# A change to a kernel

A Trainium2 kernel in raw Bass. Each change is traced through the code before it is run; then its result is given, and at the end why.

## The inputs

The reference program's inputs, by name, type and shape:

~~~text
L0_attn_x: float32 [8, 512, 128]
L0_attn_kernel: float32 [3, 16, 128, 64]
L0_attn_WO: float32 [1, 1024, 128]
L0_ffn_W_r: float32 [128, 128]
L0_ffn_W_k: float32 [128, 128]
L0_ffn_W_v: float32 [128, 128]
L0_ffn_mu_r: float32 [128]
L0_ffn_mu_k: float32 [128]
L1_attn_Wq: float32 [256, 128]
L1_attn_Wk: float32 [256, 128]
L1_attn_Wv: float32 [128, 128]
L1_attn_Wo: float32 [128, 128]
L1_attn_gamma: float32 [16]
L1_attn_beta: float32 [16]
L1_ffn_router_w: float32 [8, 128]
L1_ffn_w1: float32 [8, 128, 512]
L1_ffn_b1: float32 [8, 512]
L1_ffn_w2: float32 [8, 512, 128]
L1_ffn_b2: float32 [8, 128]
~~~

## The kernel

This version passes the check below. Parts that the changes do not touch are left out, as marked.

~~~python
import concourse.bass as bass
from concourse import mybir
from contextlib import ExitStack
F32 = mybir.dt.float32
F32R = mybir.dt.float32r
ALU = mybir.AluOpType
ACT = mybir.ActivationFunctionType
AX = mybir.AxisListType
P = 128
B, S, D = 8, 512, 128
TILES = S // P
NT = B * TILES
H, DH = 16, 64
PAIRS = H // 2
# ... lines 15 to 21 left out
E, HID = 8, 512
HT = HID // P
# ... lines 24 to 26 left out
AHEAD = 1
# ... lines 28 to 34 left out
def split_lo(nc, lo, src, hi):
    return nc.vector.tensor_tensor(lo, src, hi.bitcast(F32), ALU.subtract)
def product(nc, out, w, x, start=True, stop=True):
    (wh, wl), (xh, xl) = w, x
    nc.tensor.matmul(out, wl, xh, start=start, stop=False)
    nc.tensor.matmul(out, wh, xh, start=False, stop=False)
    return nc.tensor.matmul(out, wh, xl, start=False, stop=stop)
def prob_d2_kernel(nc, x, kern, wo0, w_r, w_k, w_v, mu_r, mu_k, wq1, wk1, wv1, wo1, gamma, beta,
# ... lines 43 to 45 left out
    with ctx:
# ... lines 47 to 54 left out
        ident = sb("ident", [P, P])
# ... lines 56 to 63 left out
        B1_T = sb("B1_T", [P, (E + 1) * HT])
# ... lines 65 to 75 left out
        MH = sb1("MH", [P, 2, PAIRS, P], F32R)
        ML = sb1("ML", [P, 2, PAIRS, P], F32R)
        WVH = sb1("WVH", [P, H * DH], F32R)
        WVL = sb1("WVL", [P, H * DH], F32R)
        WO = sb1("WO", [P, PAIRS, D])
        WR_T = sb1("WR_T", [P, 3, P])
        def batch(b):
            return XH[:, bass.ds(b * S, S)], XL[:, bass.ds(b * S, S)]
        PS = ctx.enter_context(nc.psum_tensor("PS", [P, 8, 512], F32))
        with ExitStack() as st:
            def tb(name, shape, dt=F32):
                return st.enter_context(nc.sbuf_tensor(name, shape, dt))
# ... lines 88 to 90 left out
            WQT = tb("WQT", [P, PAIRS, P])
            WKT = tb("WKT", [P, PAIRS, P])
# ... lines 93 to 97 left out
            RAWB1 = tb("RAWB1", [E * HT, P])
# ... lines 99 to 106 left out
            with nc.Block() as block:
# ... lines 108 to 114 left out
                def _(sp):
# ... lines 116 to 120 left out
                    wo_v = wo0[0].rearrange("(d j s) m -> s d j m", j=PAIRS, s=2)
                    for s in range(2):
                        load(WO[DH * s:DH * (s + 1), :, :], wo_v[s])
                    for k, w in enumerate((w_r, w_k, w_v, wv1, wo1)):
# ... lines 125 to 132 left out
                    for k, w in enumerate((gamma, beta)):
# ... lines 134 to 138 left out
                def _(pool):
                    link = Links(pool, g_links)
                    link(nc.gpsimd.memset(ident[:], 0.0))
                    link(nc.gpsimd.affine_select(out=ident[:], in_=ident[:], compare_op=ALU.not_equal, fill=1.0,
# ... lines 143 to 157 left out
                    nc.gpsimd.tensor_tensor(centre[:], ident[:], block_mean[:], ALU.subtract).then_inc(consts, 1)
                @block.tensor
                def _(pe):
                    pe.wait_ge(consts, 1)
                    pe.wait_ge(loaded, LOADS)
                    for k in range(3):
                        nc.tensor.transpose(PS[:, 0, k * P:(k + 1) * P], RAW[:, k, :], ident[:])
                    for k in range(2):
                        nc.tensor.transpose(PS[:, 1, k * P:(k + 1) * P], RAW[:, 3 + k, :], ident[:])
                    nc.tensor.transpose(PS[:, 1, 256:256 + E], RAWR[:], ident[0:E, 0:E])
                    nc.tensor.transpose(PS[:, 1, 288:288 + E * HT], RAWB1[:], ident[0:E * HT, 0:E * HT])
                    nc.tensor.transpose(PS[:, 1, 352:352 + E], RAWB2[:], ident[0:E, 0:E])
                    for f in range(2 * FT):
                        nc.tensor.matmul(PS[:, 2, f * P:(f + 1) * P], RAW1[:, f, :], centre[:], start=True, stop=True)
                    for w, bank in ((WQS, 3), (WKS, 5)):
                        for j in range(PAIRS):
                            last = nc.tensor.transpose(PS[:, bank + j // 4, (j % 4) * P:(j % 4 + 1) * P],
                                                       w[:, 2 * j:2 * j + 2, :].rearrange("p s d -> p (s d)"), ident[:])
                    last.then_inc(transposed, 1)
                    pe.wait_ge(copied, 2)
                    for s in range(2):
                        for j in range(PAIRS):
# ... lines 180 to 184 left out
                def _(dve):
# ... lines 186 to 194 left out
                    link(nc.vector.tensor_copy(WVH[:], WVS[:]))
                    split_lo(nc, WVL[:], WVS[:], WVH[:])
# ... lines 197 to 202 left out
                    nc.vector.memset(B1_T[:, E * HT:], 0.0)
                    nc.vector.memset(B2_T[:, E:], 0.0)
                    nc.vector.tensor_copy(B1_T[:, 0:E * HT], PS[:, 1, 288:288 + E * HT])
# ... lines 206 to 212 left out
                    m = PS[:, 0:4, :].rearrange("p a n -> p (a n)").rearrange("p (s j n) -> p s j n", s=2, j=PAIRS)
# ... lines 214 to 232 left out
        def layernorm_stage(tag, with_router):
            with ExitStack() as st:
                def tb(name, shape, dt=F32):
                    return st.enter_context(nc.sbuf_tensor(name + tag, shape, dt))
                def tsem(name):
                    return st.enter_context(nc.semaphore(name + tag))
# ... lines 239 to 243 left out
                normed, turned, stored, kept, logits, shifted, expd = map(
                    tsem, ("normed", "turned", "stored", "kept", "logits", "shifted", "expd"))
                with nc.Block() as block:
# ... lines 247 to 259 left out
                    def _(pe):
                        with pe.Fori(0, B // 2) as b0_half:
                            for p in range(2):
                                b = 2 * b0_half + p
                                pe.wait_ge(normed, b + 1)
                                for t in range(TILES):
                                    last = nc.tensor.transpose(PS[:, p, t * P:(t + 1) * P], XS[:, p, t, :], ident[:])
# ... lines 267 to 276 left out
                    def _(dve):
# ... lines 278 to 283 left out
                        with dve.Fori(0, B // 2) as b0_half:
                            for p in range(2):
                                b = 2 * b0_half + p
                                if with_router:
                                    dve.wait_ge(logits, b0_half * 2 + AHEAD)
# ... lines 289 to 291 left out
                                                                   MEAN[:, bass.ds(tok, 1)], RSTD[:, bass.ds(tok, 1)],
                                                                   ALU.subtract, ALU.mult)
                                last.then_inc(normed, 1)
                            for p in range(2):
                                b = 2 * b0_half + p
                                inner = Links(dve, v_links, before + b)
                                dve.wait_ge(kept, b + 1)
                                hi, lo = batch(b)
                                inner(nc.vector.tensor_copy(hi, XT[:, p, :]))
                                split_lo(nc, lo, XT[:, p, :], hi)
                        if with_router:
                            link.n = before + B
                            dve.wait_ge(logits, B + AHEAD)
                            lg = PS[:, 2, 0:NT * E].rearrange("p (t e) -> p t e", e=E)
                            wide = LX[:].unsqueeze(2).broadcast_to([P, NT, E])
                            link(nc.vector.tensor_reduce(LX[:], lg, AX.X, ALU.max))
                            nc.vector.tensor_tensor(LG[:], lg, wide, ALU.subtract).then_inc(shifted, 1)
                            dve.wait_ge(expd, 1)
                            link(nc.vector.tensor_reduce(LX[:], LG[:], AX.X, ALU.add))
                            link(nc.vector.reciprocal(LX[:], LX[:]))
                            for b in range(B):
                                nc.vector.tensor_tensor(SC[:, :, b * E:(b + 1) * E], LG[:, b * TILES:(b + 1) * TILES, :],
                                                        LX[:, b * TILES:(b + 1) * TILES].unsqueeze(2).broadcast_to([P, TILES, E]),
                                                        ALU.mult)
                    if with_router:
                        @block.sync
                        def _(sp):
                            sp.sem_inc(logits, AHEAD)
        layernorm_stage("1", False)
        with ExitStack() as st:
            def tb(name, shape, dt=F32):
                return st.enter_context(nc.sbuf_tensor(name, shape, dt))
            def tsem(name):
                return st.enter_context(nc.semaphore(name))
            GH = tb("GH", [P, 2, 2, S], F32R)
# ... lines 327 to 333 stand in the diff
            RSUM = tb("RSUM", [P, 2, 2])
            RINV = tb("RINV", [P, 2, 2])
            s_ready = tsem("s_ready")
            max_ready = tsem("max_ready")
            exp_ready = tsem("exp_ready")
            inv_ready = tsem("inv_ready")
            p_ready = tsem("p_ready")
            t_ready = tsem("t_ready")
            ta_copied = tsem("ta_copied")
            tb_copied = tsem("tb_copied")
            ga_ready = tsem("ga_ready")
# ... lines 345 to 352 stand in the diff
            o_copied = tsem("o_copied")
            wo_ready = tsem("wo_ready")
            added = tsem("added")
            zeros = tsem("zeros")
            gh_ready = tsem("gh_ready")
            norm_begun = tsem("norm_begun")
            with nc.Block() as block:
                @block.tensor
                def _(pe):
                    def scores(n, par, i, b):
                        if i == 0:
                            pe.wait_ge(ga_copied, n + 1)
                            pe.wait_ge(gb_copied, n + 1)
                        for s in range(2):
                            last = product(nc, PS[:, 2 * (i % 2) + s, :],
                                           (GH[:, par, s, i * P:(i + 1) * P], GL[:, par, s, i * P:(i + 1) * P]), batch(b))
                        last.then_inc(s_ready, 1)
                    def project_a(n, pair, b):
# ... lines 371 to 384 stand in the diff
                        pe.wait_ge(ta_copied, c + 1 + AHEAD)
                        pe.wait_ge(tb_copied, c + 1 + AHEAD)
                        for s in range(2):
                            for t in range(TILES):
                                last = nc.tensor.transpose(PS[:, 4 + s, t * P:(t + 1) * P], PR[:, par, s, t * P:(t + 1) * P],
                                                           ident[:])
                        last.then_inc(t_ready, 1)
                    def outputs(n, par, tiles):
                        if tiles[0] == 0:
                            pe.wait_ge(ta_copied, 4 * n + 5 + AHEAD)
                            pe.wait_ge(tb_copied, 4 * n + 5 + AHEAD)
                            pe.wait_ge(v_copied, n + 1 + AHEAD)
                        for t in tiles:
                            for s in range(2):
                                last = nc.tensor.matmul(PS[DH * s:DH * (s + 1), 7, :], V[:, par, t, DH * s:DH * (s + 1)],
                                                        PT[:, par, s, t, :], start=(t == 0), stop=(t == TILES - 1),
                                                        skip_group_check=True)
                        if tiles[-1] == TILES - 1:
                            last.then_inc(o_ready, 1)
                    def project_out(n, pair):
                        pe.wait_ge(o_copied, n + 2)
                        nc.tensor.matmul(PS[:, 6, :], WO[:, pair, :], OT[:], start=True, stop=True).then_inc(wo_ready, 1)
# ... lines 407 to 415 stand in the diff
                            par, nxt = h % 2, (h + 1) % PAIRS
                            nb = b + (h + 1) // PAIRS
# ... lines 418 to 428 stand in the diff
                            scores(n, par, 2, b)
# ... lines 430 to 438 stand in the diff
                    pe.wait_ge(v_copied, n + 1 + AHEAD)
                    outputs(n - 1, 1, range(TILES))
                    pe.wait_ge(added, n + AHEAD)
                    project_out(n - 1, PAIRS - 1)
                @block.vector
                def _(dve):
                    def row_max(c, par):
                        dve.wait_ge(s_ready, c + 1)
                        nc.vector.tensor_reduce(NMAX[:, par, :], PS[:, 2 * par:2 * par + 2, :], AX.X, ALU.max,
                                                negate=True).then_inc(max_ready, 1)
                    def invert(c, par):
                        dve.wait_ge(exp_ready, c + 1)
                        nc.vector.reciprocal(RINV[:, par, :], RSUM[:, par, :]).then_inc(inv_ready, 1)
                    def copy_turned(c, par, i):
                        dve.wait_ge(t_ready, c + 2)
                        nc.vector.tensor_copy(PT[:, par, 0, :, i * P:(i + 1) * P],
                                              PS[:, 4, :].rearrange("p (t q) -> p t q", q=P)).then_inc(ta_copied, 1)
# ... lines 456 to 464 stand in the diff
                    def accumulate(n, block_at, first):
                        dve.wait_ge(wo_ready, n + 2)
                        dve.wait_ge(added, n + 1 + AHEAD)
                        acc = ACCT[:, bass.ds(block_at * S, S)]
                        if first:
                            nc.vector.tensor_copy(acc, PS[:, 6, :]).then_inc(added, 1)
                        else:
                            nc.vector.tensor_tensor(acc, PS[:, 6, :], acc, ALU.add).then_inc(added, 1)
                    dve.sem_inc(ta_copied, AHEAD)
                    dve.sem_inc(added, AHEAD)
# ... lines 475 to 494 stand in the diff
                            copy_o(n - 1)
                            invert(4 * n + 2, 0)
                            copy_turned(4 * n + 1, par, 1)
                            row_max(4 * n + 3, 1)
                            accumulate(n - 1, b if h == 0 else b + 1, h == 1)
                            invert(4 * n + 3, 1)
                            copy_turned(4 * n + 2, par, 2)
                    n = B * PAIRS
                    copy_turned(4 * n - 1, 1, 3)
                    copy_o(n - 1)
                    accumulate(n - 1, B, False)
                @block.scalar
                def _(act):
                    def exps(c, par):
                        act.wait_ge(max_ready, c + 1)
                        for s in range(2):
                            last = nc.scalar.activation(PR[:, par, s, :], PS[:, 2 * par + s, :], ACT.Exp,
                                                        bias=NMAX[:, par, s:s + 1], accum_out=RSUM[:, par, s:s + 1])
                        last.then_inc(exp_ready, 1)
                    def copy_g(n, par, s):
                        act.wait_ge((ga_ready, gb_ready)[s], n + 1)
                        nc.scalar.activation(GH[:, par, s, :], PS[:, 6 + s, :], ACT.Copy).then_inc(gh_ready, 1)
                    def copy_turned(c, par, i):
                        act.wait_ge(t_ready, c + 2)
                        nc.scalar.activation(PT[:, par, 1, :, i * P:(i + 1) * P],
# ... lines 520 to 526 stand in the diff
                    copy_g(0, 0, 0)
                    copy_g(0, 0, 1)
                    copy_v(0, 0)
                    with act.Fori(0, B) as b:
                        for h in range(PAIRS):
                            n = b * PAIRS + h
                            par = h % 2
                            copy_g(n + 1, 1 - par, 0)
                            copy_g(n + 1, 1 - par, 1)
                            exps(4 * n, 0)
                            copy_turned(4 * n - 1, 1 - par, 3)
                            exps(4 * n + 1, 1)
# ... lines 539 to 546 stand in the diff
                def _(pool):
                    def normalise(c, par):
                        pool.wait_ge(inv_ready, c + 1)
                        pool.sem_inc(norm_begun, 1)
                        for s in range(2):
                            last = nc.gpsimd.tensor_scalar(PR[:, par, s, :], PR[:, par, s, :], RINV[:, par, s:s + 1], 1.0,
                                                           ALU.mult, ALU.mult)
                        last.then_inc(p_ready, 1)
                    pool.sem_inc(p_ready, AHEAD)
                    with pool.Fori(0, 2 * B * PAIRS) as c0_half:
                        c0 = 2 * c0_half
                        for p in range(2):
                            normalise(c0 + p, p)
        with ExitStack() as st:
            def tb(name, shape, dt=F32):
                return st.enter_context(nc.sbuf_tensor(name, shape, dt))
            def tsem(name):
                return st.enter_context(nc.semaphore(name))
            XP = tb("XP", [P, 2, S + 1])
            XD = tb("XD", [P, 2, S])
            XR = tb("XR", [P, 2, 2, S])
            R = tb("R", [P, 2, S])
            K = tb("K", [P, 2, S])
            Y = tb("Y", [P, 2, S])
            X1 = tb("X1", [P, 2, TILES, D])
            links, mixed, rk_ready, r_done, k_done, v_ready, y_done, y_turned, x1_done, x1_kept = map(
                tsem, ("links2", "mixed", "rk_ready", "r_done", "k_done", "v2_ready", "y_done", "y_turned", "x1_done", "x1_kept"))
            k_pos = tsem("k_pos")
            with nc.Block() as block:
                @block.vector
                def _(dve):
                    def mix(b, p, base):
                        link = Links(dve, links, base)
                        hi, lo = batch(b)
                        link(nc.vector.tensor_tensor(XP[:, p, 1:S + 1], hi.bitcast(F32), lo.bitcast(F32), ALU.add))
                        link(nc.vector.tensor_tensor(XD[:, p, :], XP[:, p, 1:S + 1], XP[:, p, 0:S], ALU.subtract))
# ... lines 583 to 587 left out
                    def finish(b, p):
                        link = Links(dve, links, 6 + 5 * b)
                        dve.wait_ge(v_ready, b + 1)
# ... lines 591 to 610 left out
                def _(pe):
# ... lines 612 to 617 left out
                    with pe.Fori(0, B // 2) as b0_half:
                        for p in range(2):
# ... lines 620 to 622 left out
                            nc.tensor.matmul(PS[:, 4 + p, :], WR_T[:, 2, :], K[:, p, :], start=True, stop=True).then_inc(v_ready, 1)
                            pe.wait_ge(y_done, b + 1)
                            for t in range(TILES):
                                last = nc.tensor.transpose(PS[:, 6 + p, t * P:(t + 1) * P], Y[:, p, t * P:(t + 1) * P], ident[:])
# ... lines 627 to 641 left out
        with ExitStack() as st:
            def tb(name, shape, dt=F32):
                return st.enter_context(nc.sbuf_tensor(name, shape, dt))
            def tsem(name):
                return st.enter_context(nc.semaphore(name))
# ... lines 647 to 661 left out
            turned, links, gated, stored, cleared = map(tsem, ("sc_turned", "links3", "gated", "gate_stored", "cleared"))
            with nc.Block() as block:
                @block.tensor
                def _(pe):
                    for t in range(TILES):
                        last = nc.tensor.transpose(PS[0:B * E, 0, t * P:(t + 1) * P], SC[:, t, :], ident[:])
# ... lines 668 to 685 left out
                def _(pool):
# ... lines 687 to 696 left out
                    for n, (base, sign) in enumerate(((-HD, 1), (2 * HD - 1, -1))):
# ... lines 698 to 709 left out
            XB = tb("XB", [P, 2, S], F32R)
# ... lines 711 to 714 left out
            QH = tb("QH", [P, FT, S], F32R)
            QL = tb("QL", [P, FT, S], F32R)
            KH = tb("KH", [P, FT, S], F32R)
            KL = tb("KL", [P, FT, S], F32R)
# ... lines 719 to 723 left out
            links, pj_ready, pj_copied, squared, summed, root_done, pj_normed, xb_ready = map(
                tsem, ("links4", "pj_ready", "pj_copied", "squared4", "summed4", "root_done", "pj_normed", "xb_ready"))
            qk_turned, q_ready, k_ready, kh_ready, kl_ready, v_ready, v_copied = map(
                tsem, ("qk_turned", "q_ready", "k_ready", "kh_ready", "kl_ready", "v_ready4", "v_copied4"))
            sc_ready, sq_done, masked, nd_ready, nd_copied, five_ready, five_read = map(
                tsem, ("sc_ready", "sq_done", "masked", "nd_ready", "nd_copied", "five_ready", "five_read"))
            mask_begun, square_begun = map(tsem, ("mask_begun", "square_begun"))
            FIVES = GROUPS + 2
            with nc.Block() as block:
                @block.tensor
                def _(pe):
                    def project(n, t, bank):
                        for k, (x, w) in enumerate(((1, WQKH), (0, WQKH), (0, WQKL))):
                            last = nc.tensor.matmul(PS[:, bank, :], XB[:, x, t * P:(t + 1) * P], w[:].rearrange("p f n -> p (f n)"),
                                                    start=(k == 0), stop=(k == 2))
                        last.then_inc(pj_ready, 1)
                    def turn(m, f, bank):
                        for t in range(TILES):
                            last = nc.tensor.transpose(PS[:, bank, t * P:(t + 1) * P], PJ[:, t, (FT * m + f) * P:(FT * m + f + 1) * P],
                                                       ident[:])
                        last.then_inc(qk_turned, 1)
                    def values():
                        for t in range(TILES):
                            for k, (x, w) in enumerate(((1, WV1H), (0, WV1H), (0, WV1L))):
                                last = nc.tensor.matmul(PS[:, 6, t * P:(t + 1) * P], XB[:, x, t * P:(t + 1) * P], w[:],
                                                        start=(k == 0), stop=(k == 2))
                        last.then_inc(v_ready, 1)
                    def scores(hh, h):
# ... lines 752 to 755 left out
                        for t in range(TILES):
                            pe.wait_ge(sq_done, TILES * hh + t + 1)
                            keys = slice(t * P, (t + 1) * P)
                            product(nc, PS[:, t, t * P:S], (KMH[:, slot, keys], KML[:, slot, keys]),
                                    (QH[:, f, t * P:S], QL[:, f, t * P:S])).then_inc(sc_ready, 1)
                    def outputs(g, r):
                        pe.wait_ge(masked, HPG * (g + 1) + AHEAD)
                        pe.wait_ge(nd_copied, g + 1 + AHEAD)
# ... lines 764 to 769 left out
                    def turn_outputs(g, r, use):
                        pe.wait_ge(nd_copied, g + 2 + AHEAD)
                        pe.wait_ge(five_read, use + AHEAD)
                        for t in range(TILES):
                            last = nc.tensor.transpose(PS[:, 5, t * P:(t + 1) * P], ND[:, r % 2, t * P:(t + 1) * P], ident[:])
                        last.then_inc(five_ready, 1)
                    def turn_back(use):
                        pe.wait_ge(five_read, use + AHEAD)
                        for t in range(TILES):
                            last = nc.tensor.transpose(PS[:, 5, t * P:(t + 1) * P], YN[:, t, :], ident[:])
                        last.then_inc(five_ready, 1)
                    def project_out(use):
                        pe.wait_ge(five_read, use + AHEAD)
                        nc.tensor.matmul(PS[:, 5, :], WVO_T[:, 1, :], YT, start=True, stop=True).then_inc(five_ready, 1)
                    pe.sem_inc(sc_ready, SC_AHEAD)
                    pe.wait_ge(xb_ready, 1)
# ... lines 786 to 792 left out
                    with pe.Fori(0, B) as b:
                        g, use = GROUPS * b, FIVES * b
                        for h in range(H1):
# ... lines 796 to 802 left out
                            elif h == 2:
                                pe.wait_ge(q_ready, 2 * b + 2)
                                values()
                            elif h == 3:
                                turn_outputs(g - 1, 3, use)
                            elif h == 4:
                                pe.wait_ge(xb_ready, b + 2)
# ... lines 810 to 812 left out
                            elif h == 5:
                                outputs(g, 0)
                                pe.wait_ge(v_copied, b + 1)
# ... lines 816 to 840 left out
                def _(act):
# ... lines 842 to 856 left out
                    act.sem_inc(nd_copied, AHEAD)
# ... lines 858 to 871 left out
                def _(dve):
                    def load_batch(b):
                        hi, lo = batch(b)
                        nc.vector.tensor_copy(XB[:, 0, :], hi.bitcast(F32))
                        nc.vector.tensor_copy(XB[:, 1, :], lo.bitcast(F32)).then_inc(xb_ready, 1)
# ... lines 877 to 887 left out
                    def take_turned(m, u, f, bank, link):
# ... lines 889 to 891 left out
                        elif not isinstance(u, int):
                            dve.wait_ge(k_ready, u)
                        link(nc.vector.tensor_scalar(QK[:], PS[:, bank, :], GB[:, 0:1], GB[:, 1:2], ALU.mult, ALU.add))
                        hi, lo = ((QH, QL), (KH, KL))[m]
                        link(nc.vector.tensor_copy(hi[:, f, :], QK[:]))
                        split_lo(nc, lo[:, f, :], QK[:], hi[:, f, :]).then_inc((q_ready, k_ready)[m], 1)
# ... lines 898 to 901 left out
                    def divide(r, use, link):
                        dve.wait_ge(five_ready, use + 1)
                        dve.wait_ge(five_read, use + AHEAD)
# ... lines 905 to 915 left out
                    load_batch(0)
                    dve.sem_inc(five_read, AHEAD)
# ... lines 918 to 928 left out
                    with dve.Fori(0, B) as b:
                        link = Links(dve, links, base + PER_B * b)
                        use = FIVES * b
                        for h in range(H1):
# ... lines 933 to 941 left out
                            elif h == 3:
                                dve.wait_ge(v_ready, b + 1)
                                nc.vector.tensor_copy(V1[:, :, :, 0:HD].rearrange("p t h d -> p (t h) d"),
                                                      PS[:, 6, :].rearrange("p (c d) -> p c d", d=HD)).then_inc(v_copied, 1)
                                load_batch(b + 1)
# ... lines 947 to 974 left out
                def _(pool):
                    def square_projection(n, t):
                        pool.wait_ge(pj_copied, n + 1)
                        if not isinstance(n, int) or n:
# ... lines 979 to 986 left out
                    pool.sem_inc(masked, AHEAD)
                    for t in range(TILES):
                        square_projection(t, t)
                    pool.wait_ge(k_ready, 1)
                    mask_low(0, 0)
                    mask_low(1, 1)
                    with pool.Fori(0, B) as b:
                        for h in range(H1):
                            if h == H1 - AWAY:
                                pool.wait_ge(k_ready, 2 * b + 3)
                            elif h == HPT - AWAY:
                                pool.wait_ge(k_ready, 2 * b + 2)
                            mask_low(H1 * b + h + AWAY, (h + AWAY) % H1)
                            if 5 <= h < 9:
                                square_projection(TILES * b + h - 1, h - 5)
                            pool.wait_ge(sq_done, TILES * (H1 * b + h + 1) + TILES)
                            slot = A[:, h % (2 * HPG), 0, 0:P]
                            diag = bass.AP(slot.tensor, slot.offset, [A[:].ap[0], [S + P, TILES], [1, P]])
                            nc.gpsimd.tensor_tensor(diag, diag, causal[:].unsqueeze(1).broadcast_to([P, TILES, P]),
                                                    ALU.mult).then_inc(masked, 1)
        with ExitStack() as st:
            def tb(name, shape, dt=F32):
                return st.enter_context(nc.sbuf_tensor(name, shape, dt))
            def tsem(name):
                return st.enter_context(nc.semaphore(name))
            W1 = tb("W1", [P, 2, HID])
            W2 = tb("W2", [P, 2, HID])
            W1H = tb("W1H", [P, 2, HID], F32R)
            W1L = tb("W1L", [P, 2, HID], F32R)
            W2H = tb("W2H", [P, 2, HID], F32R)
            W2L = tb("W2L", [P, 2, HID], F32R)
            BC = tb("BC", [P, 2, HT + 1])
            HB = tb("HB", [P, 2, HT, S])
            HH = tb("HH", [P, 2, HT, S], F32R)
            HL = tb("HL", [P, 2, HT, S], F32R)
            GT = tb("GT", [P, 2, S])
            TMP = tb("TMP", [P, 2, S])
            w_sem = [tsem(f"w_loaded{k}") for k in range(2)]
# ... lines 1025 to 1031 stand in the diff
                def _(sp):
                    def load_weights(e, k):
                        sp.dma_start(W1[:, k, :], w1[bass.ds(e, 1)].rearrange("a d n -> (a d) n")).then_inc(w_sem[k], 16)
                        sp.dma_start(W2[:, k, :].rearrange("p (j d) -> p j d", d=D),
                                     w2[bass.ds(e, 1)].rearrange("a (j p) d -> (a p) j d", p=P)).then_inc(w_sem[k], 16)
                    def gates_of(e):
                        with sp.Fori(0, B // 2) as b_half:
                            for p in range(2):
                                b = 2 * b_half + p
                                sp.wait_ge(scaled, e * B + b - 1 + TWO)
                                sp.dma_start(GT[:, p, :], gate_dram[bass.ds(b * E + e, 1), :].broadcast_to([P, S])).then_inc(g_sem[p], 16)
                    load_weights(0, 0)
                    load_weights(1, 1)
                    with sp.Fori(0, E // 2 - 1) as e_half:
                        for k in range(2):
                            sp.wait_ge(w_split, 2 * e_half + k + 1)
                            load_weights(2 * e_half + k + 2, k)
                            gates_of(2 * e_half + k)
                    gates_of(E - 2)
                    sp.wait_ge(w_split, E - 1)
                    sp.sem_inc(w_sem[0], 32)
                    gates_of(E - 1)
                @block.tensor
                def _(pe):
                    def hidden(n, k, b, j):
                        cols = slice(j * P, (j + 1) * P)
                        pe.wait_ge(gelu_done, HT * n + j + 1)
                        product(nc, PS[:, j, :], (W1H[:, k, cols], W1L[:, k, cols]), batch(b)).then_inc(h_ready, 1)
                    def output(n, k, p, j):
                        cols = slice(j * P, (j + 1) * P)
                        pe.wait_ge(low_done, HT * n + j + 1)
                        last = product(nc, PS[:, 4 + p, :], (W2H[:, k, cols], W2L[:, k, cols]),
                                       (HH[:, p, j, :], HL[:, p, j, :]), start=(j == 0), stop=(j == HT - 1))
                        if j == HT - 1:
                            last.then_inc(y_ready, 1)
                    def step(n, k, p, next_k, next_b):
                        hidden(n + 1, next_k, next_b, 0)
                        hidden(n + 1, next_k, next_b, 1)
                        pe.wait_ge(scaled, n - 1 + TWO)
                        output(n, k, p, 0)
                        hidden(n + 1, next_k, next_b, 2)
                        output(n, k, p, 1)
                        hidden(n + 1, next_k, next_b, 3)
                        output(n, k, p, 2)
                        output(n, k, p, 3)
                    pe.wait_ge(w_split, 1)
                    for j in range(HT):
                        hidden(0, 0, 0, j)
                    with pe.Fori(0, E // 2) as e_half:
                        for k in range(2):
                            e = 2 * e_half + k
                            with pe.Fori(0, B // 2 - 1) as b_half:
                                for p in range(2):
                                    b = 2 * b_half + p
                                    step(e * B + b, k, p, k, b + 1)
                            step(e * B + B - 2, k, 0, k, B - 1)
                            pe.wait_ge(w_split, e + 2)
                            step(e * B + B - 1, k, 1, 1 - k, 0)
                @block.scalar
                def _(act):
                    def high(n, p, j):
                        act.wait_ge(gelu_done, HT * n + j + 1 + HT)
                        nc.scalar.activation(HH[:, p, j, :], HB[:, p, j, :], ACT.Copy).then_inc(high_done, 1)
                    act.sem_inc(gelu_done, HT)
                    with act.Fori(0, E // 2) as e_half:
                        for k in range(2):
                            e = 2 * e_half + k
                            act.wait_ge(b_ready, e + 1)
                            act.sem_inc(e_begun, 1)
                            with act.Fori(0, B // 2) as b_half:
                                for p in range(2):
                                    n = e * B + 2 * b_half + p
                                    for j in range(HT):
# ... lines 1105 to 1113 stand in the diff
                        nc.vector.tensor_copy(BC[:, k, 0:HT], B1_T[:, bass.ds(e * HT, HT)])
                        nc.vector.tensor_copy(BC[:, k, HT:HT + 1], B2_T[:, bass.ds(e, 1)]).then_inc(b_ready, 1)
                        dve.wait_ge(w_sem[k], 16 * e + 32 - 16 * k)
                        nc.vector.tensor_copy(W1H[:, k, :], W1[:, k, :])
                        nc.vector.tensor_copy(W2H[:, k, :], W2[:, k, :]).then_inc(w_high, 1)
                        dve.wait_ge(w_high, e + 1)
                        split_lo(nc, W1L[:, k, :], W1[:, k, :], W1H[:, k, :])
                        split_lo(nc, W2L[:, k, :], W2[:, k, :], W2H[:, k, :]).then_inc(w_split, 1)
                    dve.sem_inc(scaled, TWO)
                    prepare(0, 0)
                    with dve.Fori(0, E // 2) as e_half:
                        for k in range(2):
                            e = 2 * e_half + k
                            dve.wait_ge(scaled, e * B + TWO)
                            prepare(e + 1, 1 - k)
                            with dve.Fori(0, B // 2) as b_half:
                                for p in range(2):
# ... lines 1131 to 1137 stand in the diff
                                    dve.wait_ge(added, n - 1 + TWO)
                                    nc.vector.scalar_tensor_tensor(TMP[:, p, :], PS[:, 4 + p, :], BC[:, k, HT:HT + 1], GT[:, p, :],
                                                                   ALU.add, ALU.mult).then_inc(scaled, 1)
                @block.gpsimd
                def _(pool):
                    pool.sem_inc(added, TWO)
                    with pool.Fori(0, E) as e:
                        with pool.Fori(0, B // 2) as b_half:
                            for p in range(2):
                                b = 2 * b_half + p
                                n = e * B + b
                                pool.wait_ge(added, n + TWO)
                                pool.wait_ge(scaled, n + 1 + TWO)
                                pool.sem_inc(add_begun, 1)
                                acc = ACCT[:, bass.ds((b + 1) * S, S)]
                                nc.gpsimd.tensor_tensor(acc, acc, TMP[:, p, :], ALU.add).then_inc(added, 1)
        with ExitStack() as st:
            def tb(name, shape, dt=F32):
                return st.enter_context(nc.sbuf_tensor(name, shape, dt))
            def tsem(name):
                return st.enter_context(nc.semaphore(name))
            YC = tb("YC", [P, 2, S])
            RES = tb("RES", [P, 2, TILES, D])
            copied, turned, summed = map(tsem, ("copied6", "turned6", "summed6"))
            out_sem = [tsem(f"stored6_{p}") for p in range(2)]
            with nc.Block() as block:
                @block.vector
                def _(dve):
                    with dve.Fori(0, B // 2) as b0_half:
                        b0 = 2 * b0_half
                        for p in range(2):
                            b = b0 + p
                            nc.vector.tensor_copy(YC[:, p, :], ACCT[:, bass.ds((b + 1) * S, S)]).then_inc(copied, 1)
                        for p in range(2):
                            b = b0 + p
# ... lines 1173 to 1177 left out
                def _(pe):
                    with pe.Fori(0, B // 2) as b0_half:
                        b0 = 2 * b0_half
                        for p in range(2):
                            b = b0 + p
                            pe.wait_ge(copied, b + 1)
                            for t in range(TILES):
                                last = nc.tensor.transpose(PS[:, p, t * P:(t + 1) * P], YC[:, p, t * P:(t + 1) * P], ident[:])
# ... lines 1186 to 1217 left out
~~~

## The check

Each version is built for the chip and then run in the instruction-level simulator with its race detector on. The run must end, and the outputs must be finite and agree with the reference within bounds. A version can fail by a data race, a semaphore race, a deadlock, NaN or inf, wrong values, a read of memory that it has not written, or a refusal by the build. The simulator fills memory that was never written with NaN and refuses most reads of bytes that still belong to an earlier tile.

## Change 1, to the kernel above

~~~diff
--- before.py
+++ after.py
@@ -327,7 +327,7 @@
             GL = tb("GL", [P, 2, 2, S], F32R)
             PR = tb("PR", [P, 2, 2, S])
             PT = tb("PT", [P, 2, 2, TILES, S])
-            VT = tb("VT", [P, S])
+            XB = tb("XB1", [P, 2, S], F32R)
             V = tb("V", [P, 2, TILES, P])
             OT = tb("OT", [P, S])
             NMAX = tb("NMAX", [P, 2, 2])
@@ -345,8 +345,7 @@
             gb_ready = tsem("gb_ready")
             ga_copied = tsem("ga_copied")
             gb_copied = tsem("gb_copied")
-            vt_ready = tsem("vt_ready")
-            vt_copied = tsem("vt_copied")
+            xb_ready = tsem("xb_ready1")
             v_ready = tsem("v_ready")
             v_copied = tsem("v_copied")
             o_ready = tsem("o_ready")
@@ -371,14 +370,13 @@
                         product(nc, PS[:, 6, :], (MH[:, 0, pair, :], ML[:, 0, pair, :]), batch(b)).then_inc(ga_ready, 1)
                     def project_b(n, pair, b):
                         product(nc, PS[:, 7, :], (MH[:, 1, pair, :], ML[:, 1, pair, :]), batch(b)).then_inc(gb_ready, 1)
-                    def values_t(n, pair, b):
+                    def values(n, pair):
                         pe.wait_ge(ga_copied, n + 1)
                         cols = slice(pair * P, (pair + 1) * P)
-                        product(nc, PS[:, 6, :], (WVH[:, cols], WVL[:, cols]), batch(b)).then_inc(vt_ready, 1)
-                    def values(n):
-                        pe.wait_ge(vt_copied, n + 1)
                         for t in range(TILES):
-                            last = nc.tensor.transpose(PS[:, 7, t * P:(t + 1) * P], VT[:, t * P:(t + 1) * P], ident[:])
+                            for k, (part, w) in enumerate(((1, WVH), (0, WVH), (0, WVL))):
+                                last = nc.tensor.matmul(PS[:, 6, t * P:(t + 1) * P], XB[:, part, t * P:(t + 1) * P], w[:, cols],
+                                                        start=(k == 0), stop=(k == 2))
                         last.then_inc(v_ready, 1)
                     def turn(c, par):
                         pe.wait_ge(p_ready, c + 1 + AHEAD)
@@ -407,9 +405,8 @@
                     pe.wait_ge(zeros, 1)
                     project_a(0, 0, 0)
                     project_b(0, 0, 0)
-                    values_t(0, 0, 0)
-                    pe.wait_ge(gb_copied, 1)
-                    values(0)
+                    pe.wait_ge(xb_ready, 1)
+                    values(0, 0)
                     with pe.Fori(0, B) as b:
                         for h in range(PAIRS):
                             n = b * PAIRS + h
@@ -418,11 +415,12 @@
                             scores(n, par, 0, b)
                             pe.wait_ge(added, n + AHEAD)
                             project_a(n + 1, nxt, nb)
-                            pe.wait_ge(v_copied, n + 1 + AHEAD)
                             project_b(n + 1, nxt, nb)
                             turn(4 * n - 1, 1)
                             scores(n, par, 1, b)
-                            values_t(n + 1, nxt, nb)
+                            if nxt == 0:
+                                pe.wait_ge(xb_ready, nb + 1)
+                            values(n + 1, nxt)
                             pe.wait_ge(gb_copied, n + 2)
                             outputs(n - 1, 1 - par, range(0, 2))
                             turn(4 * n, 0)
@@ -430,9 +428,8 @@
                             outputs(n - 1, 1 - par, range(2, TILES))
                             turn(4 * n + 1, 1)
                             scores(n, par, 3, b)
-                            pe.wait_ge(vt_copied, n + 2)
+                            pe.wait_ge(v_copied, n + 2 + AHEAD)
                             project_out(n - 1, (h - 1) % PAIRS)
-                            values(n + 1)
                             turn(4 * n + 2, 0)
                     n = B * PAIRS
                     turn(4 * n - 1, 1)
@@ -456,9 +453,10 @@
                     def split_g(n, par, s):
                         dve.wait_ge(gh_ready, 2 * n + s + 1)
                         split_lo(nc, GL[:, par, s, :], PS[:, 6 + s, :], GH[:, par, s, :]).then_inc((ga_copied, gb_copied)[s], 1)
-                    def copy_vt(n):
-                        dve.wait_ge(vt_ready, n + 1)
-                        nc.vector.tensor_copy(VT[:], PS[:, 6, :]).then_inc(vt_copied, 1)
+                    def load_batch(b):
+                        hi, lo = batch(b)
+                        nc.vector.tensor_copy(XB[:, 0, :], hi.bitcast(F32))
+                        nc.vector.tensor_copy(XB[:, 1, :], lo.bitcast(F32)).then_inc(xb_ready, 1)
                     def copy_o(n):
                         dve.wait_ge(o_ready, n + 2)
                         nc.vector.tensor_copy(OT[:], PS[:, 7, :]).then_inc(o_copied, 1)
@@ -475,20 +473,22 @@
                     nc.vector.memset(PR[:, 1, :, :], 0.0)
                     nc.vector.memset(PT[:, 1, :, :, :], 0.0)
                     nc.vector.memset(V[:, 1, :, :], 0.0).then_inc(zeros, 1)
+                    load_batch(0)
                     split_g(0, 0, 0)
                     split_g(0, 0, 1)
-                    copy_vt(0)
                     with dve.Fori(0, B) as b:
                         for h in range(PAIRS):
                             n = b * PAIRS + h
                             par = h % 2
                             row_max(4 * n, 0)
+                            if h == PAIRS - 1:
+                                dve.wait_ge(v_ready, n + 1)
+                                load_batch(b + 1)
                             split_g(n + 1, 1 - par, 0)
                             split_g(n + 1, 1 - par, 1)
                             copy_turned(4 * n - 1, 1 - par, 3)
                             invert(4 * n, 0)
                             row_max(4 * n + 1, 1)
-                            copy_vt(n + 1)
                             invert(4 * n + 1, 1)
                             copy_turned(4 * n, par, 0)
                             row_max(4 * n + 2, 0)
@@ -520,7 +520,9 @@
                                              PS[:, 5, :].rearrange("p (t q) -> p t q", q=P), ACT.Copy).then_inc(tb_copied, 1)
                     def copy_v(n, par):
                         act.wait_ge(v_ready, n + 1)
-                        nc.scalar.activation(V[:, par, :, :], PS[:, 7, :].rearrange("p (t q) -> p t q", q=P),
+                        if not isinstance(n, int):
+                            act.wait_ge(o_ready, n)
+                        nc.scalar.activation(V[:, par, :, :], PS[:, 6, :].rearrange("p (t q) -> p t q", q=P),
                                              ACT.Copy).then_inc(v_copied, 1)
                     act.sem_inc(tb_copied, AHEAD)
                     act.sem_inc(v_copied, AHEAD)
@@ -539,8 +541,8 @@
                             copy_turned(4 * n, par, 0)
                             exps(4 * n + 2, 0)
                             copy_turned(4 * n + 1, par, 1)
+                            copy_v(n + 1, 1 - par)
                             exps(4 * n + 3, 1)
-                            copy_v(n + 1, 1 - par)
                             copy_turned(4 * n + 2, par, 2)
                     copy_turned(4 * B * PAIRS - 1, 1, 3)
                 @block.gpsimd
@@ -1025,7 +1027,7 @@
             g_sem = [tsem(f"gates_loaded{k}") for k in range(2)]
             b_ready, h_ready, gelu_done, high_done, low_done, y_ready, scaled, added, w_split, links = map(
                 tsem, ("b_ready", "h_ready5", "gelu_done", "high_done", "low_done", "y_ready5", "scaled", "added5", "w_split", "links5"))
-            w_high, add_begun, e_begun = map(tsem, ("w_high", "add_begun", "e_begun"))
+            w_high, add_begun, e_begun, odd_done = map(tsem, ("w_high", "add_begun", "e_begun", "odd_done"))
             TWO = 2
             with nc.Block() as block:
                 @block.sync
@@ -1105,9 +1107,8 @@
                                         act.wait_ge(h_ready, HT * n + j + 1)
                                         nc.scalar.activation(HB[:, p, j, :], PS[:, j, :], ACT.Gelu,
                                                              bias=BC[:, k, j:j + 1]).then_inc(gelu_done, 1)
-                                        if j:
+                                        if j % 2:
                                             high(n, p, j - 1)
-                                    high(n, p, HT - 1)
                 @block.vector
                 def _(dve):
                     def prepare(e, k):
@@ -1131,7 +1132,12 @@
                                     b = 2 * b_half + p
                                     n = e * B + b
                                     for j in range(HT):
-                                        dve.wait_ge(high_done, HT * n + j + 1)
+                                        if j % 2:
+                                            dve.wait_ge(gelu_done, HT * n + j + 1 + HT)
+                                            nc.vector.tensor_copy(HH[:, p, j, :], HB[:, p, j, :]).then_inc(odd_done, 1)
+                                            dve.wait_ge(odd_done, HT // 2 * n + j // 2 + 1)
+                                        else:
+                                            dve.wait_ge(high_done, HT // 2 * n + j // 2 + 1)
                                         split_lo(nc, HL[:, p, j, :], HB[:, p, j, :], HH[:, p, j, :]).then_inc(low_done, 1)
                                     dve.wait_ge(y_ready, n + 1)
                                     dve.wait_ge(g_sem[p], 16 * e * (B // 2) + 16 * b_half + 16)
~~~

### Trace

**Step 1. Hunks in order.**
- Buffers: `VT` [P, S] goes and `XB` (named "XB1") [P, 2, S] F32R arrives, so +2 KiB per partition.
- Semaphores: `vt_ready`/`vt_copied` go, `xb_ready` arrives.
- PE `values_t` and `values` become one `values(n, pair)`: 12 matmuls into bank 6, replacing a product in bank 6 plus transposes in bank 7.
- PE prologue: `pe.wait_ge(gb_copied, 1)` removed, `xb_ready` wait added.
- PE loop: `pe.wait_ge(v_copied, n + 1 + AHEAD)` before `project_b` is removed. `values(n + 1, nxt)` moves up. `v_copied` n+2+AHEAD is awaited before `project_out`.
- DVE: `copy_vt` becomes `load_batch`, called once before the loop and at h == 7.
- ACT: `copy_v` reads bank 6, waits `o_ready` when n is symbolic, and moves before `exps(4n+3)`.
- Expert stage: odd-j `HH` copies move from ACT to DVE with `odd_done`, and `high_done` counts halve.

**Step 2. Is the new values product legal and equal?**
The stationary operand is `XB[:, part, t*P:(t+1)*P]` [D, 128 tokens], the moving one `w[:, cols]` [D, 128], both F32R in SBUF, and the output is 128 fp32 columns of one bank. The result is x @ W per token tile, the layout that `V[:, par, t, :]` had. Terms are lo·WVH + hi·WVH + hi·WVL, the same three as `product`. Each tile's `start` clears the written-bits of the whole bank, but the preceding tile's group has already ended, and matmuls complete in program order. The values hold.

**Step 3. `XB` contents and reuse.**
`load_batch(0)` raises `xb_ready` to 1, and PE waits 1 before `values(0, 0)`. At b=0, h=7, n=7, DVE waits `v_ready` ≥ 8, which `values(7)` reached in trip 6, the last reader of batch 0. It then writes and makes `xb_ready` 2, and PE at `nxt == 0` waits nb+1 = 2. At b=7 it loads batch 8, which `project_a` already read before the change through `batch(nb)`. No cycle: DVE waits on the previous trip's PE work. Stale or early reads of `XB` are excluded.

**Step 4. V slots.**
`copy_v(n+1)` writes `V[1-par]`, which `outputs(n-1)` reads, now later on PE than `values(n+1)`. The count of `o_ready` after outputs(m) is m+2. The new wait is `o_ready` ≥ n+1, satisfied exactly by outputs(n-1). For n=0 it demands 1, from outputs(-1). `copy_v(0, 0)` skips the wait, and V[0] has no earlier reader. The slot reuse is held by `act.wait_ge(o_ready, n)`.

**Step 5. Can the moved waits deadlock?**
In trip n, PE waits `v_copied` n+3 before `project_out`. ACT reaches `copy_v(n+1)` after `copy_turned(4n+1)`, needing t_ready 4n+3, which `turn(4n+1, 1)` supplies earlier on PE. The o_ready increment is earlier still. `exps(4n+2)` needs `row_max(4n+2)`, before `accumulate` on DVE. `accumulate(n-1)` waits wo_ready and comes after `row_max(4n+3)`. No ring closes.

**Step 6. Bank 7 without the `v_copied` wait.**
Its users are now `project_b`, then `outputs`. In trip n, project_b(n+1) follows the previous trip's `project_out(n-2)`, which waited `o_copied` n, hence copy_o(n-2). For trip 0, `scores(0)` waits `gb_copied` 1, so the prologue's bank 7 content has been read by ACT and DVE. `outputs(n-1)` follows `gb_copied` n+2. Bank 7 is ordered.

**Step 7. Bank 6 in a middle trip.**
At n=3: `project_a(4)` waits `added` 4, then copy_g/split_g lift ga_copied to 5, and `values(4)` waits 5. `copy_v(4)` makes v_copied 6, `project_out(2)` waits 3+2+1 = 6, accumulate(2) makes added 5, and `project_a(5)` waits `added` 5. The chain is complete. After the loop, n=64: `v_copied` 66 and `added` 65 precede the last project_out, also sound.

**Step 8. Bank 6 at the first trip: what stands between `values(0, 0)` and `project_a(1)`?**
PE order: `values(0, 0)` writes bank 6 and increments v_ready to 1. Then `scores(0, 0, 0, 0)` waits `ga_copied` 1 and `gb_copied` 1, met by DVE's split_g(0). Then `pe.wait_ge(added, n + AHEAD)` waits 1. DVE gives that 1 unconditionally with `dve.sem_inc(added, AHEAD)`, since the first accumulate comes later in trip 0. Then `project_a(1)` writes `PS[:, 6, :]`, its body having no wait.

The reader is ACT's `copy_v(0, 0)`: it waits v_ready 1 and reads `PS[:, 6, :]`, then increments v_copied to 2. Does any PE wait before project_a(1) depend on it? xb_ready, ga_copied, gb_copied and added all come from DVE actions that need only `copy_g(0, ...)`, which precede copy_v on ACT. `zeros` is earlier. The first v_copied wait that demands 2 or more is the one for 3 before `project_out(-1)`, after project_a(1). The `v_copied` wait of outputs(-1) demands only 1, and it too comes later.

Formerly bank 7 held V and the removed `v_copied` n+1+AHEAD = 2 wait guarded it, while bank 6 was covered by `vt_copied` 1. In the new version the guard for n=0 is absent. The scores(0) matmuls on banks 0 and 1 only take time; they order nothing. The Trainium skill's PSUM page says a TensorE write against a ScalarE read in one bank and quadrant must be semaphore-guarded, and that the chip does not arbitrate. This is an unordered write after read of the same bytes.

**Step 9. Expert stage.**
ACT now does `high` at j=1 for 0 and at j=3 for 2, so high_done is 2n+1, 2n+2, matching `HT // 2 * n + j // 2 + 1`. For odd j DVE waits gelu_done 4n+j+1+4, copies, then waits odd_done 2n+1 or 2n+2 before split_lo reads `HH`. PE's low_done wait covers both the odd copy and HL. Rewriting `HH[p]` at n+2 comes after y_ready n+1 on DVE, and on ACT after h_ready of n+2, issued behind output(n). Rewriting `HB` has the same h_ready cover. Nothing fails here.

**Step 10. Weighing.**
Space grows 2 KiB and the full total is not printed. The new names "XB1" and "xb_ready1" differ from the later stage's. The sole finding is step 8, present in the dependency graph on every schedule. Even if the copy usually ends during scores(0), no wait makes it so. The forecast is that the race detector reports PE's `project_a(1)` against ACT's `copy_v(0, 0)` on bank 6, before any numerical result matters.

Verdict before the run: it fails with a data race (chance of passing: 5 in 100).

### Result

The version failed with a data race.

~~~text
PsumBankConflict: PSUM bank conflict (core 0): Activation READ(PS) and the earlier PE WRITE(PS) both use PSUM bank 6, partitions 0-31, and nothing orders them: the earlier instruction is PE instruction #103 and engine Activation is only synchronized with PE instructions through #94.
Prior Instruction I-548 :  PE Matmult out=[dt.float32@PS_set+3072:[[4096, 128], [1, 512]]] in=[dt.float32r@XL_set:R[PE_tmp_539][[4608, 128], [1, 512]], dt.float32r@MH_set+128:[[2048, 128], [1, 128]]] start_tensor_calc=False stop_tensor_calc=True tile_size=(128, 128) tile_position=(0, 0)  update:S[ga_ready]++1
Current Instruction I-2003 : ACT Activation wait:S[v_ready]>=1 out=[dt.float32@V_set:[[1024, 128], [1, 512]]] in=[dt.float32@PS_set+3072:[[4096, 128], [1, 512]], 0, 1, 0] func=ActivationFunctionType.Copy  update:S[v_copied]++1
~~~

## Trying a fix

Step 8 found this. I-548, the last matmul of `project_a(1)` (`MH_set+128`), is PE #103; I-2003 is `copy_v(0, 0)`, ordered only through #94, nine matmuls earlier. The repair must supply `v_copied` 2 before `project_a(1)`; later trips inherit it from `project_out`, so the prologue suffices.

~~~diff
--- before.py
+++ after.py
@@ -408,4 +408,5 @@
                     pe.wait_ge(xb_ready, 1)
                     values(0, 0)
+                    pe.wait_ge(v_copied, 1 + AHEAD)
                     with pe.Fori(0, B) as b:
                         for h in range(PAIRS):
~~~

`v_copied` reaches 2 only after ACT's `copy_v(0, 0)`, which needs the two `copy_g(0, ...)` calls and `v_ready` 1, all supplied before PE stops, so no ring closes. It also puts `values(1)`'s increment after ACT's first wait. Later counts stay: `project_out(n - 1)` waits n+3. The remaining risk is a fault hidden later, chiefly in the expert stage's `HH` copies, whose counts recount cleanly. Chance of passing: 90 in 100.

The patched version passed the check.

The pass confirms that one `v_copied` wait of 1 + AHEAD in the prologue is enough in the simulator; the patched version was not run on a chip. The patch cures the fault and keeps the whole change. It gives up the overlap of `copy_v(0, 0)` with the first `scores(0, ...)`. A wait directly before `project_a(n + 1, nxt, nb)` would keep that overlap, at the price of a wait in every trip.

## Why change 1 failed

The deciding rule is in the message and in the Trainium skill's page "PSUM — Partial Sum Buffer": TensorE and ScalarE accesses to one bank and quadrant need ordering. A chip is exposed too: an overlap raises `PSUM_COLLISION` and mostly spoils the read, and a late read takes the wrong product. Whether they overlap there is not run.

The trace in hindsight. The forecast was right. Step 8 decided it, by listing each PE wait between `values(0, 0)` and `project_a(1)` and finding that none needs `copy_v(0, 0)`. Its claim that the first `v_copied` demand of 2 or more is the 3 before `project_out(-1)` recounts correctly as 0 + 2 + 1. Step 7's values 6 and 5, and step 9's 2n+1 and 2n+2, also hold. The patched version's pass fits the closings on `XB`, the V slots, bank 7, deadlock and the expert stage for the simulator; on a chip they are not run.

To carry over. When a product moves to another PSUM bank, list the waits between the moved write's reader and the next writer of the new bank. Do this separately for the first trip, where a semaphore given a head start can meet the wait with no reader done.
